# Input loads regrouped by batch row and K half, with a different staging-ring assignment for the first group and staged register loads of the sorted ids

A Trainium2 kernel in raw Bass, reviewed for correctness before it was run.

## The reference

~~~python
import numpy as np
import jax
import jax.numpy as jnp
def _softmax(x, axis=-1):
    return jax.nn.softmax(x, axis=axis)
def _gelu(x):
    return jax.nn.gelu(x, approximate=True)
def _silu(x):
    return jax.nn.silu(x)
def _sigmoid(x):
    return jax.nn.sigmoid(x)
def _layernorm(x, axis=-1, eps=1e-05):
    m = jnp.mean(x, axis=axis, keepdims=True)
    v = jnp.var(x, axis=axis, keepdims=True)
    return (x - m) / jnp.sqrt(v + eps)
def _scatter_add(tgt, idx, src, axis=0):
    return tgt.at[idx].add(src)
def _segment_sum(src, seg, n):
    return jax.ops.segment_sum(src, seg, n)
kernel_name = 'mk_cond_resid_d2_seqx_r2_b89433'
def setup_inputs(seed: int=0):
    np.random.seed(seed)
    _w = jnp.asarray
    def _rec_inputs():
        import jax
        import jax.numpy as jnp
        _rk = jax.random.key(seed)
        x = -0.000125 + 0.9999 * jax.random.normal(jax.random.fold_in(_rk, 1), (32, 128, 2048), jnp.float32)
        _lenS = 128 - jax.random.randint(jax.random.fold_in(_rk, 7), (32,), 0, max(1, 128 // 4) + 1, jnp.int32)
        _lenS2 = 128 - jax.random.randint(jax.random.fold_in(_rk, 8), (32,), 0, max(1, 128 // 4) + 1, jnp.int32)
        itok_B_1_7 = jax.random.randint(jax.random.fold_in(_rk, 11), (32,), 1, 8, jnp.int32)
        itok_B_1_14 = jax.random.randint(jax.random.fold_in(_rk, 12), (32,), 1, 15, jnp.int32)
        return (x, itok_B_1_7, itok_B_1_14)
    x, itok_B_1_7, itok_B_1_14 = _rec_inputs()
    def _L0_cond_setup():
        import jax, jax.numpy as jnp
        import numpy as np
        B, S, D_IN, D_OUT = (4, 1024, 2048, 2048)
        N_ADAPTERS, MAX_RANK = (8, 16)
        key = jax.random.key(seed)
        ks = jax.random.split(key, 7)
        x = jax.random.normal(ks[0], (B, S, D_IN), dtype=jnp.float32)
        weight = jax.random.normal(ks[1], (D_OUT, D_IN), dtype=jnp.float32) * (1.0 / np.sqrt(D_IN))
        bias = jax.random.normal(ks[2], (D_OUT,), dtype=jnp.float32) * 0.01
        lora_a_weights = jax.random.normal(ks[3], (N_ADAPTERS, MAX_RANK, D_IN), dtype=jnp.float32) * (1.0 / np.sqrt(D_IN))
        lora_b_weights = jax.random.normal(ks[4], (N_ADAPTERS, D_OUT, MAX_RANK), dtype=jnp.float32) * 0.02
        scaling_factors = jax.random.uniform(ks[5], (N_ADAPTERS,), dtype=jnp.float32, minval=0.5, maxval=2.0)
        adapter_id = jax.random.randint(ks[6], (B,), 0, N_ADAPTERS, dtype=jnp.int64)
        return {'x': x, 'weight': weight, 'bias': bias, 'lora_a_weights': lora_a_weights, 'lora_b_weights': lora_b_weights, 'scaling_factors': scaling_factors, 'adapter_id': adapter_id}
    _L0_cond_all = _L0_cond_setup()
    _L0_cond_in = {k: v for k, v in _L0_cond_all.items() if k in ('weight', 'bias', 'lora_a_weights', 'lora_b_weights', 'scaling_factors')}
    del _L0_cond_all
    def _L1_cond_setup():
        import jax, jax.numpy as jnp
        import numpy as np
        B, S, D_IN = (8, 1024, 2048)
        A, D_OUT = (16, 2048)
        key = jax.random.key(seed)
        k1, k2, k3 = jax.random.split(key, 3)
        x = jax.random.normal(k1, (B, S, D_IN), dtype=jnp.float32)
        weight = jax.random.normal(k2, (A, D_OUT, D_IN), dtype=jnp.float32) * 0.02
        adapter_ids = jax.random.randint(k3, (B,), 0, A, dtype=jnp.int64)
        return {'x': x, 'weight': weight, 'adapter_ids': adapter_ids}
    _L1_cond_all = _L1_cond_setup()
    _L1_cond_in = {k: v for k, v in _L1_cond_all.items() if k in ('weight',)}
    del _L1_cond_all
    return {'x': x, 'itok_B_1_7': itok_B_1_7, 'itok_B_1_14': itok_B_1_14, 'L0_cond_weight': _L0_cond_in['weight'], 'L0_cond_bias': _L0_cond_in['bias'], 'L0_cond_lora_a_weights': _L0_cond_in['lora_a_weights'], 'L0_cond_lora_b_weights': _L0_cond_in['lora_b_weights'], 'L0_cond_scaling_factors': _L0_cond_in['scaling_factors'], 'L1_cond_weight': _L1_cond_in['weight']}
def reference(x, itok_B_1_7, itok_B_1_14, L0_cond_weight, L0_cond_bias, L0_cond_lora_a_weights, L0_cond_lora_b_weights, L0_cond_scaling_factors, L1_cond_weight):
    import jax
    import jax.numpy as jnp
    def _L0_cond_ref(x, weight, bias, lora_a_weights, lora_b_weights, scaling_factors, adapter_id):
        import jax, jax.numpy as jnp
        import numpy as np
        B, S, D_IN, D_OUT = (4, 1024, 2048, 2048)
        N_ADAPTERS, MAX_RANK = (8, 16)
        base = jnp.einsum('bsi,oi->bso', x, weight) + bias
        a_sel = lora_a_weights[adapter_id]
        b_sel = lora_b_weights[adapter_id]
        scale = scaling_factors[adapter_id]
        low = jnp.einsum('bsi,bri->bsr', x, a_sel)
        delta = jnp.einsum('bsr,bor->bso', low, b_sel)
        return base + scale[:, None, None] * delta
    def _L1_cond_ref(x, weight, adapter_ids):
        import jax, jax.numpy as jnp
        import numpy as np
        B, S, D_IN = (8, 1024, 2048)
        A, D_OUT = (16, 2048)
        w = weight[adapter_ids]
        return jnp.einsum('bij,bkj->bik', x, w)
    x = x + _L0_cond_ref(x, L0_cond_weight, L0_cond_bias, L0_cond_lora_a_weights, L0_cond_lora_b_weights, L0_cond_scaling_factors, itok_B_1_7)
    x = x + _L1_cond_ref(x, L1_cond_weight, itok_B_1_14)
    return x
_drawn_inputs = setup_inputs
def setup_inputs(seed=0):
    import zlib
    import numpy as np
    out = dict(_drawn_inputs(seed))
    spreads = {}
    factors = {'L0_cond_bias': 8.0}
    for name, (base, spread) in spreads.items():
        noise = np.random.default_rng([zlib.crc32(name.encode()), seed]).standard_normal(out[name].shape)
        drawn = base * np.exp(spread * noise) if base else spread * noise
        out[name] = jnp.asarray(drawn.astype(out[name].dtype))
    for name, factor in factors.items():
        out[name] = (out[name] * factor).astype(out[name].dtype)
    return out
~~~

## The kernel before

This version passed the check below.

~~~python
from contextlib import ExitStack
import concourse.bass as bass
from concourse import mybir
F32 = mybir.dt.float32
F32R = mybir.dt.float32r
I32 = mybir.dt.int32
ALU = mybir.AluOpType
ACT = mybir.ActivationFunctionType
P = 128
NB = 32
G = 4
NG = NB // G
NP = NB // 2
N2 = 2 * 128
T = 16
NA = 8
RANK = 16
NW = 16
C0 = T + 1
S0 = 4
SA = 2
BSLOT = 3
C1 = 4
S1 = 16
XI = 8
R0 = 2
R1 = 3
RY = 8
RW = 4
RX = 2
BANKS = 3
NOUT = 2
LEAD = 12
LATE = 4
def n0_of(g, c, s):
    return g * (SA + T * S0) + (SA + (c - 1) * S0 if c else 0) + s
def n1_of(pair, kc, s):
    return (pair * C1 + kc) * S1 + s
def plan_blocks():
    blocks, carry = [], []
    for g in range(NG + 1):
        first = [("L0", g, c, s, h) for c in range(C0) for s in range(S0 if c else SA) for h in range(2)]
        pairs = range(2 * g - 2, 2 * g) if g else []
        second = [("L1", pair, kc, s) for pair in pairs for kc in range(C1) for s in range(S1)]
        alone, rest = (first[:2 * SA], first[2 * SA:]) if g < NG else ([], [])
        for i in range(max(len(alone), len(carry))):
            blocks += alone[i:i + 1] + carry[i:i + 1]
        carry = second[len(second) - LATE:] if rest and LATE else []
        second = second[:len(second) - len(carry)]
        done = 0
        for i in range(len(rest)):
            blocks.append(rest[i])
            until = (i + 1) * len(second) // len(rest)
            blocks += second[done:until]
            done = until
        blocks += second[done:]
    return blocks
def plan_splits(first0, last0, first1, last1):
    splits = []
    def add(kind, index, free, need):
        splits.append((max(free + 0.5, need - LEAD), need, kind, index))
    for g in range(NG):
        for c in range(C0):
            for s in range(S0 if c else SA):
                n = n0_of(g, c, s)
                add("W0", (g, c, s), last0[n - R0] if n >= R0 else -1, first0[n] + (0 if c else 0.15))
        for i in range(XI):
            free = last0[n0_of(g - 1, T, i // 2)] if g else -1
            add("X", (g, i), free, first0[n0_of(g, 0, i // 4)] + 0.1 * i)
        for q in range(2):
            at = last0[n0_of(g - 1, 10 + q, 0)] if g else last0[n0_of(0, 1, q)] + 0.1
            splits.append((at + 0.5, first0[n0_of(g, 1, BSLOT)], "B", (g, q, 0)))
            at = first0[n0_of(g, 3 + q, 0)]
            splits.append((at + 0.5, first0[n0_of(g, 9, BSLOT)], "B", (g, q, 1)))
    for pair in range(NP):
        g = pair // 2
        for kc in range(C1):
            for s in range(S1):
                n = n1_of(pair, kc, s)
                add("W1", (pair, kc, s), last1[n - R1] if n >= R1 else -1, first1[n])
        for u in range(8):
            made = last0[n0_of(g, 2 * u + 2, S0 - 1)] + 0.2
            v = 8 * pair + u - RY
            free = last1[n1_of(v // 8, C1 - 1, 2 * (v % 8) + 1)] if v >= 0 else -1
            need = first1[n1_of(pair, 0, 2 * u)]
            if g + 1 < NG:
                need = min(need, last0[n0_of(g + 1, 1 + 8 * (pair % 2), S0 - 1)] - 6 + 0.1 * u + LEAD)
            add("Y", (pair, u), max(made, free), need)
    splits.sort()
    return splits
def program(nc, xt, a0, w0, w1, bt, bias, row, col, seq, half, scal, eye, out):
    blocks = plan_blocks()
    first0, last0, first1, last1 = {}, {}, {}, {}
    for at, block in enumerate(blocks):
        if block[0] == "L0":
            n = n0_of(*block[1:4])
            first0.setdefault(n, at)
            last0[n] = at
        else:
            n = n1_of(*block[1:4])
            first1[n] = last1[n] = at
    splits = plan_splits(first0, last0, first1, last1)
    number = {(kind, *index): n for n, (_, _, kind, index) in enumerate(splits)}
    with ExitStack() as ctx:
        def sb(name, shape, dt=F32):
            return ctx.enter_context(nc.sbuf_tensor(name, shape, dt))
        def sem(name):
            return ctx.enter_context(nc.semaphore(name))
        xh = sb("xh", [P, T, G * P], F32R)
        xl = sb("xl", [P, T, G * P], F32R)
        ybuf = sb("ybuf", [P, T * G * P])
        yh = sb("yh", [P, RY, 2, 2, P], F32R)
        yl = sb("yl", [P, RY, 2, 2, P], F32R)
        w0s = sb("w0s", [P, R0, 2, 4, P], F32R)
        w1h = sb("w1h", [P, R1, 2, 512], F32R)
        w1l = sb("w1l", [P, R1, 2, 512], F32R)
        bs = sb("bs", [P, 2, T * P], F32R)
        lows = sb("lows", [P, G * P], F32R)
        wraw = sb("wraw", [P, RW, 1024])
        xraw = sb("xraw", [P, RX, 1024])
        ost = sb("ost", [P, NOUT, 512])
        eye_s = sb("eye_s", [P, P])
        bias_s = sb("bias_s", [P, T])
        wide = ybuf[0:NB, 0:3 * P].rearrange("p (k n) -> p k n", k=3)
        key_row, before_s = ybuf[0:NB, 384:416], ybuf[0:NB, 416:448]
        seq_s, table = ybuf[0:NB, 448:481], ybuf[0:NB, 484:487]
        key_col, rank = ybuf[0:NB, 488:489], ybuf[0:NB, 490:491]
        row_i, col_i = ybuf[0:NB, 512:544].bitcast(I32), ybuf[0:NB, 544:546].bitcast(I32)
        sorted_f = sb("sorted_f", [P, 3, NB])
        order_i = sb("order_i", [1, 4, NB], I32)
        mask = sb("mask", [P, NB])
        part = sb("part", [P, NB])
        half_s = sb("half_s", [P, NB])
        scal_s = sb("scal_s", [P, NA])
        acc0 = [ctx.enter_context(nc.psum_tensor(f"acc0_{i}", [P, 512], F32)) for i in range(BANKS)]
        acc1 = [ctx.enter_context(nc.psum_tensor(f"acc1_{i}", [P, 512], F32)) for i in range(4)]
        acca = ctx.enter_context(nc.psum_tensor("acca", [P, 512], F32))
        s_const = sem("s_const")
        s_eye = sem("s_eye")
        s_ids = sem("s_ids")
        s_key = sem("s_key")
        s_put = sem("s_put")
        s_order = sem("s_order")
        s_blank = sem("s_blank")
        s_mask = sem("s_mask")
        s_wraw = [sem(f"s_wraw{i}") for i in range(RW)]
        s_xraw = [sem(f"s_xraw{i}") for i in range(RX)]
        s_diag = sem("s_diag")
        s_hi = sem("s_hi")
        s_lo = sem("s_lo")
        s_w0 = sem("s_w0")
        s_w1 = sem("s_w1")
        s_ev0 = sem("s_ev0")
        s_low = sem("s_low")
        s_ev1 = sem("s_ev1")
        s_out = [sem(f"s_out{i}") for i in range(NOUT)]
        y_places = ybuf[:, :].rearrange("p (a o c n) -> p a o c n", a=2, o=8, c=2)
        def y_tile(g, o):
            return y_places[:, o // 8, o % 8] if g % 2 == 0 else y_places[:, :, o % 8, o // 8]
        def y_unit(pair, u):
            o1, o0, b1 = u // 4, 2 * (u % 4), pair % 2
            if pair // 2 % 2 == 0:
                v = y_places[:, o1, o0:o0 + 2, b1]
            else:
                v = y_places[:, b1, o0:o0 + 2, o1]
            return v.rearrange("p o (b t) -> p o b t", b=2)
        place, landed, before, diag_count = {}, {}, {}, {}
        wlist, xlist = [], []
        diagonals = 0
        for n, (_, _, kind, index) in enumerate(splits):
            if kind == "Y":
                continue
            ring, size = (xlist, RX) if kind in ("X", "B") else (wlist, RW)
            k = len(ring)
            place[n] = k % size
            before[n] = ring[k - size] if k >= size else None
            landed[n] = (landed[before[n]] if k >= size else 0) + 16 * transfers(kind, index)
            ring.append(n)
            if diag_blocks(kind, index):
                diagonals += 1
                diag_count[n] = diagonals
        def raw_of(n):
            kind = splits[n][2]
            if kind == "X":
                return xraw[:, place[n], :]
            if kind == "B":
                return xraw[0:2 * RANK, place[n], :]
            if kind == "W0" and splits[n][3][1] == 0:
                return wraw[:, place[n], 0:512]
            return wraw[:, place[n], 0:512 if kind == "W0" else 1024]
        def raw_sem(n):
            return (s_xraw if splits[n][2] in ("X", "B") else s_wraw)[place[n]]
        loads = []
        for n in sorted(place):
            kind, index = splits[n][2:4]
            key = before[n] + 0.5 if before[n] is not None else -1
            if kind == "X" and index[0] and index[1] < RX:
                key = max(key, number["W0", index[0] - 1, 12 + index[1], 0] + 0.5)
            loads.append((key, n))
        loads.sort()
        scalar_tasks, vector_tasks = [], []
        for n, (key, _, kind, index) in enumerate(splits):
            scalar_tasks.append((key, n, "hi", index))
            vector_tasks.append((key, n, "lo", index))
        vector_tasks.append((3, 0, "mask", None))
        for g in range(NG):
            vector_tasks.append((last0[n0_of(g, 0, SA - 1)] + 0.6, g, "low", None))
            for o in range(T):
                vector_tasks.append((last0[n0_of(g, o + 1, S0 - 1)] + 0.6, g * T + o, "ev0", (g, o)))
        for i in range(NB * C1):
            at = last1[S1 * (i // 2) + S1 - 1] + 0.1 * (i % 2)
            scalar_tasks.append((at + 0.6, i, "ev1", None))
            scalar_tasks.append((at + 1.1, i, "store", None))
        scalar_tasks.sort(key=lambda t: t[:2])
        vector_tasks.sort(key=lambda t: t[:2])
        def load_order(eng, what, g):
            each, top = ((4, NB), (4, NW), (4, NA), (2, 2))[what]
            _, values = nc.values_load_multi_w_load_instructions(
                order_i[0:1, what, each * g:each * (g + 1)], engines=[eng.engine], min_val=0, max_val=top - 1)
            return values
        def load_flags(eng):
            _, values = nc.values_load_multi_w_load_instructions(
                order_i[0:1, 3, 0:NP], engines=[eng.engine], min_val=0, max_val=1)
            return values
        block = ctx.enter_context(nc.Block())
        @block.sync
        def _(eng):
            registers = {}
            def order(g, what):
                if g not in registers:
                    registers.pop(g - 2, None)
                    registers[g] = [load_order(eng, k, g) for k in range(4)]
                return registers[g][what]
            eng.dma_start(row_i, row).then_inc(s_ids, 16)
            eng.dma_start(seq_s, seq).then_inc(s_ids, 16)
            eng.dma_start(col_i, col).then_inc(s_ids, 16)
            eng.dma_start(half_s[:], half).then_inc(s_const, 16)
            eng.dma_start(scal_s[:], scal).then_inc(s_const, 16)
            eng.dma_start(bias_s[:], bias).then_inc(s_const, 16)
            eng.dma_start(eye_s[:], eye).then_inc(s_eye, 16)
            eng.wait_ge(s_order, 3)
            blank = False
            for _, n in loads:
                kind, index = splits[n][2:4]
                if before[n] is not None:
                    eng.wait_ge(s_lo, before[n] + 1)
                dst, done = raw_of(n), raw_sem(n)
                if kind == "W1":
                    pair, kc, s = index
                    if not blank:
                        blank = True
                        eng.wait_ge(s_blank, 1)
                    g, p = pair // 2, 2 * (pair % 2)
                    for i in range(2):
                        src = w1[bass.ds(order(g, 1)[p + i], 1), kc, s].rearrange("a p n -> (a p) n")
                        cond = {"cond": order(g, 3)[p // 2], "cond_hint": False} if i else {}
                        eng.dma_start(dst[:, 512 * i:512 * i + 512], src, **cond).then_inc(done, 16)
                elif kind == "X":
                    g, i = index
                    for b in range(G):
                        src = xt[bass.ds(order(g, 0)[b], 1), i].rearrange("a p n -> (a p) n")
                        eng.dma_start(dst[:, 2 * P * b:2 * P * (b + 1)], src).then_inc(done, 16)
                elif kind == "B":
                    g, q, h = index
                    for i in range(2):
                        src = bt[bass.ds(order(g, 2)[2 * q + i], 1), :, h * 1024:(h + 1) * 1024]
                        eng.dma_start(dst[RANK * i:RANK * (i + 1)], src.rearrange("a r n -> (a r) n"))\
                            .then_inc(done, 16)
                elif index[1] == 0:
                    g, _, s = index
                    for b in range(G):
                        src = a0[bass.ds(order(g, 2)[b], 1), s].rearrange("a p n -> (a p) n")
                        eng.dma_start(dst[:, P * b:P * b + P], src).then_inc(done, 16)
                else:
                    _, c, s = index
                    eng.dma_start(dst, w0[c - 1, s]).then_inc(done, 16)
        @block.gpsimd
        def _(eng):
            for k in range(RW):
                ins = eng.memset(wraw[:, k, 512:1024], 0.0)
            ins.then_inc(s_blank, 1)
            eng.wait_ge(s_eye, 16)
            for n in sorted(diag_count):
                kind, index = splits[n][2:4]
                eng.wait_ge(raw_sem(n), landed[n])
                for at in diag_blocks(kind, index):
                    v = wraw[:, place[n], at:at + P]
                    ins = eng.tensor_tensor(v, v, eye_s[:], ALU.add)
                ins.then_inc(s_diag, 1)
        def a_view(k):
            return w0s[:, k].rearrange("p h t n -> p (h t) n")
        def split_views(n):
            kind, index = splits[n][2:4]
            if kind == "X":
                i = index[1]
                v = raw_of(n).rearrange("p (b t n) -> p t b n", b=G, t=2)
                hi, lo = (w[:, 2 * i:2 * i + 2, :].rearrange("p t (b n) -> p t b n", b=G) for w in (xh, xl))
            elif kind == "B":
                _, q, h = index
                src, dst = raw_of(n), bs[:, q, 1024 * h:1024 * (h + 1)]
                return ([(src, dst[0:32]), (src, dst[32:64])],
                        [(src, None, dst[96:128]), (src, dst[0:32], dst[64:96])])
            elif kind == "W0" and index[1] == 0:
                v = raw_of(n).rearrange("p (b t r) -> p t b r", t=8, r=RANK)
                dst = a_view(n0_of(*index) % R0).rearrange("p t (b r) -> p t b r", r=RANK)
                hi, lo = dst[:, :, 0:G], dst[:, :, G:2 * G]
            elif kind == "W0":
                k = n0_of(*index) % R0
                v, hi, lo = raw_of(n).rearrange("p (t n) -> p t n", t=4), w0s[:, k, 0], w0s[:, k, 1]
            elif kind == "W1":
                k = n1_of(*index) % R1
                v, hi, lo = raw_of(n).rearrange("p (t n) -> p t n", t=2), w1h[:, k], w1l[:, k]
            else:
                k = (8 * index[0] + index[1]) % RY
                v, hi, lo = y_unit(*index), yh[:, k], yl[:, k]
            return [(v, hi)], [(v, hi, lo)]
        @block.scalar
        def _(eng):
            eng.wait_ge(s_order, 3)
            places = {}
            for _, n, what, index in scalar_tasks:
                if what == "ev1":
                    if n >= NOUT:
                        eng.wait_ge(s_out[n % NOUT], 16 * (n // NOUT))
                    eng.wait_ge(s_w1, S1 * (n // 2 + 1))
                    eng.copy(ost[:, n % NOUT, :], acc1[n % 4][:]).then_inc(s_ev1, 1)
                    continue
                if what == "store":
                    pair, kc = n // 2 // C1, n // 2 % C1
                    if pair // 2 not in places:
                        places = {pair // 2: load_order(eng, 0, pair // 2)}
                    b = places[pair // 2][2 * (pair % 2) + n % 2]
                    eng.wait_ge(s_ev1, n + 1)
                    eng.dma_start(out[bass.ds(b, 1), :, kc * 512:(kc + 1) * 512].rearrange("a p n -> (a p) n"),
                                  ost[:, n % NOUT, :]).then_inc(s_out[n % NOUT], 16)
                    continue
                kind = splits[n][2]
                if kind in ("X", "B", "W0", "W1"):
                    if n in diag_count:
                        eng.wait_ge(s_diag, diag_count[n])
                    else:
                        eng.wait_ge(raw_sem(n), landed[n])
                if kind == "X" and index[0]:
                    eng.wait_ge(s_w0, n0_of(index[0] - 1, T, index[1] // 2) + 1)
                elif kind == "W0" and n0_of(*index) >= R0:
                    eng.wait_ge(s_w0, n0_of(*index) - R0 + 1)
                elif kind == "W1" and n1_of(*index) >= R1:
                    eng.wait_ge(s_w1, n1_of(*index) - R1 + 1)
                elif kind == "Y":
                    pair, u = index
                    eng.wait_ge(s_ev0, pair // 2 * T + 2 * u + 2)
                    v = 8 * pair + u - RY
                    if v >= 0:
                        eng.wait_ge(s_w1, n1_of(v // 8, C1 - 1, 2 * (v % 8) + 1) + 1)
                if kind == "B" and index[0]:
                    eng.wait_ge(s_w0, n0_of(index[0] - 1, 8 + 8 * index[2], BSLOT) + 1)
                for src, hi in split_views(n)[0]:
                    ins = eng.copy(hi, src)
                ins.then_inc(s_hi, 1)
            for k in range(NOUT):
                eng.wait_ge(s_out[k], 16 * (NB * C1 // NOUT))
        @block.vector
        def _(eng):
            eng.wait_ge(s_ids, 48)
            eng.tensor_copy(table[:, 1:3], col_i).then_inc(s_key, 1)
            eng.tensor_copy(table[:, 0:1], seq_s[:, NB:NB + 1]).then_inc(s_key, 1)
            eng.scalar_tensor_tensor(out=key_row, in0=row_i, scalar=float(NB), in1=seq_s[:, 0:NB],
                                     op0=ALU.mult, op1=ALU.add).then_inc(s_key, 1)
            eng.scalar_tensor_tensor(out=key_col, in0=col_i[:, 0:1], scalar=float(NB),
                                     in1=seq_s[:, NB:NB + 1], op0=ALU.mult, op1=ALU.add).then_inc(s_key, 1)
            eng.wait_ge(s_key, 4)
            eng.tensor_scalar(before_s, key_row, key_col[:, 0:1], None, ALU.is_lt).then_inc(s_key, 1)
            eng.tensor_copy(wide, table.unsqueeze(2).to_broadcast([NB, 3, P])).then_inc(s_key, 1)
            eng.wait_ge(s_key, 6)
            eng.tensor_reduce(rank, before_s, mybir.AxisListType.X, ALU.add).then_inc(s_key, 1)
            eng.wait_ge(s_key, 7)
            eng.tensor_scalar(before_s, seq_s[:, 0:NB], rank[:, 0:1], None, ALU.is_equal).then_inc(s_key, 1)
            eng.wait_ge(s_put, 1)
            eng.tensor_copy(sorted_f[:].rearrange("p k b -> p (k b)"), acca[:, 0:3 * NB]).then_inc(s_order, 1)
            eng.wait_ge(s_order, 1)
            eng.tensor_copy(order_i[:, 0:3, :], sorted_f[0:1]).then_inc(s_order, 1)
            pairs = sorted_f[0:1, 1, :].rearrange("p (q two) -> p q two", two=2)
            eng.tensor_tensor(order_i[:, 3, 0:NP], pairs[:, :, 0], pairs[:, :, 1], ALU.not_equal)\
                .then_inc(s_order, 1)
            idsb_f = sorted_f[:, 2, :]
            for _, n, what, index in vector_tasks:
                if what == "mask":
                    eng.wait_ge(s_const, 48)
                    eng.tensor_scalar(mask[:], idsb_f, 0.0, scal_s[:, 0:1], ALU.is_equal, ALU.mult)\
                        .then_inc(s_mask, 1)
                    for a in range(1, NA):
                        eng.tensor_scalar(part[:], idsb_f, float(a), scal_s[:, a:a + 1], ALU.is_equal,
                                          ALU.mult).then_inc(s_mask, 1)
                        eng.wait_ge(s_mask, 2 * a)
                        eng.tensor_tensor(mask[:], mask[:], part[:], ALU.add).then_inc(s_mask, 1)
                        eng.wait_ge(s_mask, 2 * a + 1)
                    eng.tensor_tensor(mask[:], mask[:], half_s[:], ALU.mult).then_inc(s_mask, 1)
                    eng.wait_ge(s_mask, 2 * NA)
                    continue
                if what == "low":
                    eng.wait_ge(s_w0, n0_of(n, 0, SA - 1) + 1)
                    if n:
                        eng.wait_ge(s_w0, n0_of(n - 1, T, BSLOT) + 1)
                    for q in range(2):
                        b, at = G * n + 2 * q, N2 * q
                        for row, to in ((32 * q, 0), (32 * q, 64), (64 + 32 * q, 96)):
                            m = mask[row:row + 32, b:b + 2].unsqueeze(2).to_broadcast([32, 2, P])
                            acc = acca[row:row + 32, at:at + N2].rearrange("p (b t) -> p b t", b=2)
                            dst = lows[to:to + 32, at:at + N2].rearrange("p (b t) -> p b t", b=2)
                            ins = eng.tensor_tensor(dst, acc, m, ALU.mult)
                    ins.then_inc(s_low, 1)
                    eng.wait_ge(s_low, 2 * n + 1)
                    for b in range(G):
                        row, cols = 32 * (b // 2), slice(P * b, P * b + P)
                        ins = eng.scalar_tensor_tensor(
                            out=lows[32:64, cols], in0=acca[row:row + 32, cols],
                            scalar=mask[row:row + 32, G * n + b:G * n + b + 1], in1=lows[0:32, cols],
                            op0=ALU.mult, op1=ALU.subtract)
                    ins.then_inc(s_low, 1)
                    continue
                if what == "ev0":
                    g, o = index
                    eng.wait_ge(s_w0, n0_of(g, o + 1, S0 - 1) + 1)
                    if g and o % 8 == 0:
                        eng.wait_ge(s_lo, max(number["Y", 2 * g - 2 + o // 8, u] for u in range(8)) + 1)
                    acc = acc0[n % BANKS][:].rearrange("p (b n) -> p b n", b=2)
                    eng.tensor_scalar(y_tile(g, o), acc, bias_s[:, o:o + 1], None, ALU.add).then_inc(s_ev0, 1)
                    continue
                eng.wait_ge(s_hi, n + 1)
                for src, hi, lo in split_views(n)[1]:
                    ins = eng.tensor_tensor(lo, src, hi, ALU.subtract) if hi is not None else eng.tensor_copy(lo, src)
                ins.then_inc(s_lo, 1)
        @block.tensor
        def _(eng):
            eng.wait_ge(s_key, 8)
            for k in range(3):
                ins = eng.matmul(acca[:, NB * k:NB * (k + 1)], wide[:, k, :], before_s, start=True, stop=True)
            ins.then_inc(s_put, 1)
            eng.wait_ge(s_order, 3)
            differ = load_flags(eng)
            for blk in blocks:
                if blk[0] == "L0":
                    _, g, c, s, half = blk
                    i, n = g * T + c - 1, n0_of(g, c, s)
                    if half == 0:
                        eng.wait_ge(s_lo, number["W0", g, c, s] + 1)
                    if c == 0:
                        for t in range(4 * half, 4 * half + 4):
                            j = 8 * s + t
                            if j % 2 == 0:
                                eng.wait_ge(s_lo, number["X", g, j // 2] + 1)
                            if j == 0 and g:
                                eng.wait_ge(s_low, 2 * g)
                            for m in (xh, xl):
                                ins = eng.matmul(acca[:], a_view(n % R0)[:, t, :], m[:, j, :],
                                                 start=(j == 0 and m is xh), stop=(j == T - 1 and m is xl))
                        if half == 1:
                            ins.then_inc(s_w0, 1)
                        continue
                    acc = acc0[i % BANKS][:]
                    if s == 0 and half == 0 and i >= BANKS:
                        eng.wait_ge(s_ev0, i - BANKS + 1)
                    if s == BSLOT and half == 0:
                        if c == 1:
                            eng.wait_ge(s_low, 2 * g + 2)
                        for q in range(2):
                            if c in (1, 9):
                                eng.wait_ge(s_lo, number["B", g, q, c // 8] + 1)
                            eng.matmul(acc[:, N2 * q:N2 * q + N2], bs[:, q, P * (c - 1):P * c],
                                       lows[:, N2 * q:N2 * q + N2], start=False, stop=False)
                    for t in range(2 * half, 2 * half + 2):
                        j = 4 * s + t
                        wh, wl = w0s[:, n % R0, 0, t, :], w0s[:, n % R0, 1, t, :]
                        for a, m in ((wh, xh), (wh, xl), (wl, xh)):
                            ins = eng.matmul(acc, a, m[:, j, :], start=(j == 0 and a is wh and m is xh),
                                             stop=(j == T - 1 and a is wl))
                    if half == 1:
                        ins.then_inc(s_w0, 1)
                else:
                    _, pair, kc, s = blk
                    i, n = pair * C1 + kc, n1_of(pair, kc, s)
                    if s == 0 and i >= 2:
                        eng.wait_ge(s_ev1, 2 * (i - 1))
                    if kc == 0 and s % 2 == 0:
                        eng.wait_ge(s_lo, number["Y", pair, s // 2] + 1)
                    eng.wait_ge(s_lo, number["W1", pair, kc, s] + 1)
                    k = (8 * pair + s // 2) % RY
                    for b in range(2):
                        acc = acc1[2 * (i % 2) + b][:]
                        ah, al = yh[:, k, s % 2, b, :], yl[:, k, s % 2, b, :]
                        if b == 0:
                            wh, wl = w1h[:, n % R1, 0, :], w1l[:, n % R1, 0, :]
                        else:
                            wh, wl = (w[:, n % R1, bass.ds(differ[pair], 1), :].rearrange("p a n -> p (a n)")
                                      for w in (w1h, w1l))
                        for a, m in ((ah, wh), (ah, wl), (al, wh)):
                            ins = eng.matmul(acc, a, m, start=(s == 0 and a is ah and m is wh),
                                             stop=(s == S1 - 1 and a is al))
                    ins.then_inc(s_w1, 1)
def transfers(kind, index):
    if kind == "W0":
        return G if index[1] == 0 else 1
    return {"X": G, "B": 2, "W1": 2}[kind]
def diag_blocks(kind, index):
    if kind == "W0":
        _, c, s = index
        return [((c - 1) % 4) * P] if c > 0 and (c - 1) // 4 == s else []
    if kind == "W1":
        _, kc, s = index
        return [512 * i + P * (s % 4) for i in range(2)] if s // 4 == kc else []
    return []
def kernel(x, itok_B_1_7, itok_B_1_14, L0_cond_weight, L0_cond_bias, L0_cond_lora_a_weights,
           L0_cond_lora_b_weights, L0_cond_scaling_factors, L1_cond_weight):
    import numpy as np
    import concourse.bacc as bacc
    from concourse.bass_utils import run_bass_kernel_spmd as run
    c = np.ascontiguousarray
    x = np.asarray(x)
    arrays = {
        "xt": c(x.reshape(NB, P, XI, 2, P).transpose(0, 2, 4, 3, 1)).reshape(NB, XI, P, 2 * P),
        "a0": c(np.asarray(L0_cond_lora_a_weights).reshape(NA, RANK, SA, 8, P).transpose(0, 2, 4, 3, 1))
        .reshape(NA, SA, P, 8 * RANK),
        "w0": c(np.asarray(L0_cond_weight).reshape(T, P, S0, 4, P).transpose(0, 2, 4, 3, 1)).reshape(T, S0, P, 512),
        "w1": c(np.asarray(L1_cond_weight).reshape(NW, C1, 512, S1, P).transpose(0, 1, 3, 4, 2)),
        "bt": c(np.asarray(L0_cond_lora_b_weights).transpose(0, 2, 1)),
        "bias": c(np.asarray(L0_cond_bias).reshape(T, P).T),
        "row": c(np.broadcast_to(np.asarray(itok_B_1_14).reshape(1, NB), (NB, NB))),
        "col": c(np.stack([np.asarray(itok_B_1_14), np.asarray(itok_B_1_7)], axis=1)),
        "seq": c(np.hstack([np.tile(np.arange(NB), (NB, 1)), np.arange(NB)[:, None]]).astype(np.float32)),
        "half": c((np.arange(P)[:, None] % 32 // RANK == np.arange(NB)[None, :] % 2).astype(np.float32)),
        "scal": c(np.broadcast_to(np.asarray(L0_cond_scaling_factors).reshape(1, NA), (P, NA))),
        "eye": np.eye(P, dtype=np.float32),
    }
    nc = bacc.Bacc("TRN2", target_bir_lowering=False, num_devices=1)
    aps = {name: nc.dram_tensor(name, a.shape, mybir.dt.from_np(a.dtype), kind="ExternalInput").ap()
           for name, a in arrays.items()}
    o = nc.dram_tensor("out", (NB, P, T * P), F32, kind="ExternalOutput").ap()
    program(nc, **aps, out=o)
    r = run(nc, [arrays], core_ids=[0])
    return r.results[0]["out"]
~~~

## The change

The change replaces four small DMAs per X split with one transfer per batch row and K half, 1024 columns wide, so that each X split costs one descriptor set and one contiguous layout. For the first group, all X pieces beyond the two `xraw` slots go through the four-slot `wraw` ring, which is idle at that point, so that the first matmuls start sooner. The sync engine's register loads of the sorted ids are split by table and issued ahead of need, so that they no longer stall the load stream at a group boundary.

~~~diff
--- before.py
+++ after.py
@@ -64,10 +64,10 @@
             for s in range(S0 if c else SA):
                 n = n0_of(g, c, s)
                 add("W0", (g, c, s), last0[n - R0] if n >= R0 else -1, first0[n] + (0 if c else 0.15))
         for i in range(XI):
-            free = last0[n0_of(g - 1, T, i // 2)] if g else -1
-            add("X", (g, i), free, first0[n0_of(g, 0, i // 4)] + 0.1 * i)
+            free = last0[n0_of(g - 1, T, 1 + 2 * (i // 4))] if g else -1
+            add("X", (g, i), free, first0[n0_of(g, 0, i // 4)] + 0.01 * i)
         for q in range(2):
             at = last0[n0_of(g - 1, 10 + q, 0)] if g else last0[n0_of(0, 1, q)] + 0.1
             splits.append((at + 0.5, first0[n0_of(g, 1, BSLOT)], "B", (g, q, 0)))
             at = first0[n0_of(g, 3 + q, 0)]
@@ -163,15 +163,16 @@
                 v = y_places[:, o1, o0:o0 + 2, b1]
             else:
                 v = y_places[:, b1, o0:o0 + 2, o1]
             return v.rearrange("p o (b t) -> p o b t", b=2)
-        place, landed, before, diag_count = {}, {}, {}, {}
+        place, landed, before, diag_count, in_x = {}, {}, {}, {}, {}
         wlist, xlist = [], []
         diagonals = 0
         for n, (_, _, kind, index) in enumerate(splits):
             if kind == "Y":
                 continue
-            ring, size = (xlist, RX) if kind in ("X", "B") else (wlist, RW)
+            in_x[n] = kind == "B" or (kind == "X" and (index[0] > 0 or index[1] < RX))
+            ring, size = (xlist, RX) if in_x[n] else (wlist, RW)
             k = len(ring)
             place[n] = k % size
             before[n] = ring[k - size] if k >= size else None
             landed[n] = (landed[before[n]] if k >= size else 0) + 16 * transfers(kind, index)
@@ -180,17 +181,14 @@
                 diagonals += 1
                 diag_count[n] = diagonals
         def raw_of(n):
             kind = splits[n][2]
-            if kind == "X":
-                return xraw[:, place[n], :]
+            ring = xraw if in_x[n] else wraw
             if kind == "B":
-                return xraw[0:2 * RANK, place[n], :]
-            if kind == "W0" and splits[n][3][1] == 0:
-                return wraw[:, place[n], 0:512]
-            return wraw[:, place[n], 0:512 if kind == "W0" else 1024]
+                return ring[0:2 * RANK, place[n], :]
+            return ring[:, place[n], 0:512 if kind == "W0" else 1024]
         def raw_sem(n):
-            return (s_xraw if splits[n][2] in ("X", "B") else s_wraw)[place[n]]
+            return (s_xraw if in_x[n] else s_wraw)[place[n]]
         loads = []
         for n in sorted(place):
             kind, index = splits[n][2:4]
             key = before[n] + 0.5 if before[n] is not None else -1
@@ -226,12 +224,12 @@
         @block.sync
         def _(eng):
             registers = {}
             def order(g, what):
-                if g not in registers:
-                    registers.pop(g - 2, None)
-                    registers[g] = [load_order(eng, k, g) for k in range(4)]
-                return registers[g][what]
+                if (what, g) not in registers:
+                    registers.pop((what, g - 2), None)
+                    registers[what, g] = load_order(eng, what, g)
+                return registers[what, g]
             eng.dma_start(row_i, row).then_inc(s_ids, 16)
             eng.dma_start(seq_s, seq).then_inc(s_ids, 16)
             eng.dma_start(col_i, col).then_inc(s_ids, 16)
             eng.dma_start(half_s[:], half).then_inc(s_const, 16)
@@ -256,11 +254,10 @@
                         cond = {"cond": order(g, 3)[p // 2], "cond_hint": False} if i else {}
                         eng.dma_start(dst[:, 512 * i:512 * i + 512], src, **cond).then_inc(done, 16)
                 elif kind == "X":
                     g, i = index
-                    for b in range(G):
-                        src = xt[bass.ds(order(g, 0)[b], 1), i].rearrange("a p n -> (a p) n")
-                        eng.dma_start(dst[:, 2 * P * b:2 * P * (b + 1)], src).then_inc(done, 16)
+                    src = xt[bass.ds(order(g, 0)[i % G], 1), i // G].rearrange("a p n -> (a p) n")
+                    eng.dma_start(dst, src).then_inc(done, 16)
                 elif kind == "B":
                     g, q, h = index
                     for i in range(2):
                         src = bt[bass.ds(order(g, 2)[2 * q + i], 1), :, h * 1024:(h + 1) * 1024]
@@ -271,10 +268,13 @@
                     for b in range(G):
                         src = a0[bass.ds(order(g, 2)[b], 1), s].rearrange("a p n -> (a p) n")
                         eng.dma_start(dst[:, P * b:P * b + P], src).then_inc(done, 16)
                 else:
-                    _, c, s = index
+                    g, c, s = index
                     eng.dma_start(dst, w0[c - 1, s]).then_inc(done, 16)
+                    for what, own, at in ((2, g + 1, (4, 2)), (0, g + 1, (7, 0)), (1, g, (13, 0)), (3, g, (14, 2))):
+                        if own < NG and (c, s) == at:
+                            order(own, what)
         @block.gpsimd
         def _(eng):
             for k in range(RW):
                 ins = eng.memset(wraw[:, k, 512:1024], 0.0)
@@ -291,11 +291,11 @@
             return w0s[:, k].rearrange("p h t n -> p (h t) n")
         def split_views(n):
             kind, index = splits[n][2:4]
             if kind == "X":
-                i = index[1]
-                v = raw_of(n).rearrange("p (b t n) -> p t b n", b=G, t=2)
-                hi, lo = (w[:, 2 * i:2 * i + 2, :].rearrange("p t (b n) -> p t b n", b=G) for w in (xh, xl))
+                h, b = index[1] // G, index[1] % G
+                v = raw_of(n).rearrange("p (t n) -> p t n", t=8)
+                hi, lo = (w[:, 8 * h:8 * h + 8, P * b:P * b + P] for w in (xh, xl))
             elif kind == "B":
                 _, q, h = index
                 src, dst = raw_of(n), bs[:, q, 1024 * h:1024 * (h + 1)]
                 return ([(src, dst[0:32]), (src, dst[32:64])],
@@ -340,9 +340,9 @@
                         eng.wait_ge(s_diag, diag_count[n])
                     else:
                         eng.wait_ge(raw_sem(n), landed[n])
                 if kind == "X" and index[0]:
-                    eng.wait_ge(s_w0, n0_of(index[0] - 1, T, index[1] // 2) + 1)
+                    eng.wait_ge(s_w0, n0_of(index[0] - 1, T, 1 + 2 * (index[1] // G)) + 1)
                 elif kind == "W0" and n0_of(*index) >= R0:
                     eng.wait_ge(s_w0, n0_of(*index) - R0 + 1)
                 elif kind == "W1" and n1_of(*index) >= R1:
                     eng.wait_ge(s_w1, n1_of(*index) - R1 + 1)
@@ -446,10 +446,10 @@
                         eng.wait_ge(s_lo, number["W0", g, c, s] + 1)
                     if c == 0:
                         for t in range(4 * half, 4 * half + 4):
                             j = 8 * s + t
-                            if j % 2 == 0:
-                                eng.wait_ge(s_lo, number["X", g, j // 2] + 1)
+                            if j % 8 == 0:
+                                eng.wait_ge(s_lo, max(number["X", g, j // 2 + b] for b in range(G)) + 1)
                             if j == 0 and g:
                                 eng.wait_ge(s_low, 2 * g)
                             for m in (xh, xl):
                                 ins = eng.matmul(acca[:], a_view(n % R0)[:, t, :], m[:, j, :],
@@ -499,9 +499,9 @@
                     ins.then_inc(s_w1, 1)
 def transfers(kind, index):
     if kind == "W0":
         return G if index[1] == 0 else 1
-    return {"X": G, "B": 2, "W1": 2}[kind]
+    return {"X": 1, "B": 2, "W1": 2}[kind]
 def diag_blocks(kind, index):
     if kind == "W0":
         _, c, s = index
         return [((c - 1) % 4) * P] if c > 0 and (c - 1) // 4 == s else []
@@ -516,9 +516,9 @@
     from concourse.bass_utils import run_bass_kernel_spmd as run
     c = np.ascontiguousarray
     x = np.asarray(x)
     arrays = {
-        "xt": c(x.reshape(NB, P, XI, 2, P).transpose(0, 2, 4, 3, 1)).reshape(NB, XI, P, 2 * P),
+        "xt": c(x.reshape(NB, P, 2, 8, P).transpose(0, 2, 4, 3, 1)).reshape(NB, 2, P, 8 * P),
         "a0": c(np.asarray(L0_cond_lora_a_weights).reshape(NA, RANK, SA, 8, P).transpose(0, 2, 4, 3, 1))
         .reshape(NA, SA, P, 8 * RANK),
         "w0": c(np.asarray(L0_cond_weight).reshape(T, P, S0, 4, P).transpose(0, 2, 4, 3, 1)).reshape(T, S0, P, 512),
         "w1": c(np.asarray(L1_cond_weight).reshape(NW, C1, 512, S1, P).transpose(0, 1, 3, 4, 2)),
~~~

## The check

The check is the build for the chip, then a run in the instruction-level simulator with its race detector on. The run must end, and the outputs must be finite and agree with the reference within bounds. The ways it can end:

A. it passes
B. a data race: two accesses to the same memory (SBUF, PSUM or DRAM) that nothing orders, a PSUM bank conflict among them
C. a semaphore race: a wait that different increments can meet, or an increment or clear that is not ordered with a wait and can change what the wait sees
D. deadlock or hang: instructions wait on each other for ever, whether the build finds the cycle, the simulator stops, or the run times out
E. NaN or inf turns up in an output or on the way
F. wrong values: finite, but they differ from the reference by more than the check allows
G. a read of memory that was never written or still holds another tile's data, or an access out of bounds
H. the build refuses the kernel: no space, an operand or instruction that the hardware rules do not allow, or a check of the builder such as low-precision accumulation
I. the chip stops the program with an error

## The review, before the run

**Layout and indices.** `xt` is now `(NB, 2, P, 8*P)`, with K on partitions and (tile, token) on the free axis. `split_views` reads it as `"p (t n) -> p t n", t=8` and writes `xh[:, 8*h:8*h+8, P*b:P*b+P]`. The DMA takes `order(g, 0)[i % G]` and half `i // G`, so h and b agree on both sides. The shapes match.

**Waits on X.** At j = 0 and j = 8 the tensor engine waits for the maximum of `number["X", g, j // 2 + b]`, which covers X 0..3 and X 4..7. Reuse of `xh` and `xl` waits on `n0_of(g-1, T, 1 + 2*h) + 1`. Steps s = 0,1 of the last column read j 0..7 and s = 2,3 read j 8..15, so this is right. `free` in `plan_splits` uses the same block, so program order and waits agree.

**Semaphore counts.** `transfers` gives 1 for X, matching the single DMA of 16. `landed` accumulates along whichever ring `in_x` picks, and `raw_sem` follows the same map. Each slot has its own semaphore, and a reload waits `s_lo >= before[n] + 1`, so no later increment can meet an earlier wait.

**Deadlock.** Load keys are `before + 0.5`, so every split at or below `before[n]` has its load issued earlier. The extra key for X with g > 0 points at a `W0` split of the previous group. No cycle was found.

**Registers.** `(what, g)` entries hold at most two groups, about 28 values as before. A popped entry would simply be reloaded.

**The staging ring in group 0.** All X splits of g = 0 have key -0.5 and sort by `need`. The order is X0, X1, X2, X3 (0.00 to 0.03), W0(0,0,0) at 0.15, X4..X7 (2.04 to 2.07), then W0(0,0,1) at 2.15.

`in_x` sends X0 and X1 to `xraw`. The `wraw` ring therefore receives:
- X2 in slot 0, X3 in slot 1, W0(0,0,0) in slot 2 and X4 in slot 3, all with `before` None;
- X5, X6 and X7 next, in slots 0, 1 and 2.

X uses the full width: `ring[:, place[n], 0:512 if kind == "W0" else 1024]`.

Pool also writes those columns, in `eng.memset(wraw[:, k, 512:1024], 0.0)` for all four k, and signals `s_blank`. The only wait on `s_blank` sits under `if kind == "W1"`, and the first W1 load comes long after these X loads.

Before its first load, sync waits only `s_order >= 3`. That semaphore is fed by the vector engine through `s_ids`, `s_key` and the tensor engine's `s_put`. Pool takes no part in that chain. Since `before` is None for X2, X3 and X4, there is no `s_lo` wait either.

So the DMAs of X2, X3 and X4 write `wraw[:, 0, 512:1024]`, `wraw[:, 1, 512:1024]` and `wraw[:, 3, 512:1024]` unordered with the memset. The scalar and vector reads of those columns wait only for the DMA semaphore, so they are unordered with the memset too. X7 in slot 2 follows W0(0,0,0), which has no diagonal work on Pool, so it gets no order from Pool either.

Earlier, the first ring users wrote only columns 0:512, disjoint from the memset, and W1 had its wait. In time the memset probably finishes first, because the id sort needs DMAs and several vector steps. The values would then be right, but a detector that follows semaphores sees two unordered writes. A late memset would zero tiles 4..7 of an X half.

**Other checks.** Skipped W1 second halves now see stale X data instead of zeros, which is finite and unused when `differ` is 0. The numerics and PSUM use are unchanged.

The place deserving least trust is the X branch of the sync loader when its destination is `wraw`.

Chances: A 10%, B 82%, C 2%, D 2%, E 0.5%, F 1.5%, G 1%, H 0.5%, I 0.5%.

Forecast: B.

## The result

The version failed with a data race.

~~~text
RaceCondition: Single-core race (core 0)
WRITE(wraw) without proper synchronization with prior op WRITE(wraw) which is Pool instruction #5, but this WRITE is only synchronized with Pool instructions through #4. The current op is SDMA packets on HWDGE queue of SP (qSPDynamicHW) engines 0,1,2,3,4,5,6,7,8,9,10,11,12,13,14,15 (#9 on engine 0).
Prior Instruction I-20473 :  PL Memset out=[dt.float32@wraw_set+512:[[4096, 128], [1, 512]]] mode=Const constant=0 
Current Instruction I-111 :  SP DMACopy out=[dt.float32@wraw_set:[[4096, 128], [1, 1024]], R64[SP_bcreg0_lo:SP_bcreg0_hi]] in=[dt.float32@xt_set:R[SP_tmp_109][[1024, 128], [1, 1024]], R64[SP_bcreg0_lo:SP_bcreg0_hi]] queue=qSPDynamicHW mode=Copy oob_is_err=True cce_op=AluOpType.bypass single_packet=False ant_dge_precooked=True  update:S[s_wraw0]+=16
~~~

## The repair

A later version passed the same check. Against the failing version:

~~~diff
--- before.py
+++ after.py
@@ -237,7 +237,7 @@
             eng.dma_start(bias_s[:], bias).then_inc(s_const, 16)
             eng.dma_start(eye_s[:], eye).then_inc(s_eye, 16)
             eng.wait_ge(s_order, 3)
-            blank = False
+            eng.wait_ge(s_blank, 1)
             for _, n in loads:
                 kind, index = splits[n][2:4]
                 if before[n] is not None:
@@ -245,9 +245,6 @@
                 dst, done = raw_of(n), raw_sem(n)
                 if kind == "W1":
                     pair, kc, s = index
-                    if not blank:
-                        blank = True
-                        eng.wait_ge(s_blank, 1)
                     g, p = pair // 2, 2 * (pair % 2)
                     for i in range(2):
                         src = w1[bass.ds(order(g, 1)[p + i], 1), kc, s].rearrange("a p n -> (a p) n")
~~~

## Which parts matter

Each of these was run through the same check:

- only the part of the repair at lines 248 to 250 (from `if not blank:`) of the failing version: failed with a data race, as before

## Why

**The fault.** The Pool engine clears the right half of every slot of the weight ring with `ins = eng.memset(wraw[:, k, 512:1024], 0.0)`, k = 0..3, and signals it by `ins.then_inc(s_blank, 1)` on the last one. The only wait on `s_blank` in the sync program stands under `if kind == "W1":`, at the first W1 load.

That was enough before the change. W0 loads also use the ring, but only columns 0:512, which the memset does not touch. W1 was the only kind loaded into columns 512:1024.

The change adds a second one. With `in_x[n] = kind == "B" or (kind == "X" and (index[0] > 0 or index[1] < RX))`, pieces X2 to X7 of group 0 go to `wraw`. For X, `raw_of` returns all 1024 columns. The X branch of the loader has no wait on `s_blank`.

**How the message comes about.** All X splits of group 0 have key -0.5, as do W0(0,0,0) and W0(0,0,1), so they sort by need: X0 to X3 at 0.00 to 0.03, W0(0,0,0) at 0.15, X4 to X7 at 2.04 to 2.07, W0(0,0,1) at 2.15. X0 and X1 take `xraw`. X2 is therefore the first entry of the `wraw` ring: slot 0, semaphore `s_wraw0`, `before` None.

Sync reaches that load after `eng.wait_ge(s_order, 3)` only. The chain behind `s_order` runs through the id DMAs, the vector engine and the tensor engine, never through Pool.

The message shows this pair. The prior write is `wraw_set+512:[[4096, 128], [1, 512]]`; a slot is 1024 wide, so offset 512 is the k = 0 memset. The current write is `wraw_set:[[4096, 128], [1, 1024]]` from `xt_set` with `update:S[s_wraw0]+=16`, which is the X2 load. Columns 512:1024 overlap and nothing orders the two.

By the code, X3 in slot 1 and X4 in slot 3 have the same gap. So do X5, X6 and X7, whose `s_lo` waits lead back only to splits without Pool work. The reads of these pieces by the scalar and vector engines are no better ordered. The run stopped at the first report, so none of these was shown.

**The repair.** The line that cures it is `eng.wait_ge(s_blank, 1)` in front of the load loop. Sync then issues no ring load until the last memset has signalled, so every group-0 X load comes after the clearing. This is a real ordering and does not merely silence the checker. It adds no cycle, because Pool waits on nothing before its memsets.

Removing the three lines under `kind == "W1"` cures nothing. Run alone, that part failed with a data race as before; it takes away the only `s_blank` wait and leaves the X loads as they were. In the full repair it is tidying, and the removal of `blank = False` requires it, since `if not blank:` would otherwise read an unset name. Adding the early wait and keeping the W1 wait should also pass (not run).

**Not settled.** The message does not say what Pool instruction #4 is, nor why sync is ordered with Pool up to it. No run shows whether the memset ever lands late in practice. Group 0's X pieces fill all 1024 columns of all four slots before any W1 load, so dropping the memset and `s_blank` might also serve (not run).

## On a chip

It could do harm: if a memset landed after an X2 to X7 transfer and before the split copies read it, tiles 4..7 of that batch row's K half would become zeros and the output would be wrong without any error. The code shows that nothing orders the two, and the Trainium skill's "Trainium Architecture — The Big Picture" says that engines run in parallel and synchronise only through semaphores. The memsets start at once while sync first waits for the id sort, so timing may well hide it; nothing shown measures this.

## The review in hindsight

The review was right in letter and in cause. The deciding step was to follow the new destination of the group-0 X pieces into `wraw` and ask who else writes columns 512:1024: "The only wait on `s_blank` sits under `if kind == "W1"`". It then closed the other possible route by tracing `s_order` and finding that "Pool takes no part in that chain", and by noting that `before` is None, so no `s_lo` wait helps either.

Working out the ring order with numbers put X2 in slot 0 as the first exposed write, and the tool reported a load from `xt_set` into slot 0 against the memset of slot 0. The review also explained why the old version was clean: W0 stayed in columns 0:512 and W1 had its wait.

Its list of exposed loads names X2, X3, X4 and X7 and passes over X5 and X6, which have the same gap by the code. This does not affect the result.

## What to carry to other kernels

When a change sends a new kind of data through an existing buffer, list every writer of that buffer, one-time initialisation included, and compare the exact column ranges. A wait placed in the branch of one kind does not protect another kind's loads issued before that wait is reached; a new user of the same columns that can come earlier, and that nothing else orders, needs it too, or the wait can move ahead of all such users. That the initialisation probably finishes long before is no ordering: follow the semaphore chain and see whether the completion of the initialising instruction itself is in it; an order with an earlier instruction of that engine, as with Pool #4 here, is not enough.
